# A change to a kernel

A Trainium2 kernel in raw Bass. Each change is traced through the code before it is run; then its result is given, and at the end why.

## The inputs

The reference program's inputs, by name, type and shape:

~~~text
x: float32 [50000, 96]
src: int32 [50000]
dst: int32 [50000]
edge_attr_32: float32 [50000, 32]
L0_gnn_W: float32 [96, 96]
L0_gnn_b: float32 [96]
L1_gnn_W1_msg: float32 [96, 96]
L1_gnn_W1_edge: float32 [32, 96]
L1_gnn_W1_root: float32 [96, 96]
L1_gnn_b1: float32 [96]
L1_gnn_W2_msg: float32 [96, 96]
L1_gnn_W2_edge: float32 [32, 96]
L1_gnn_W2_root: float32 [96, 96]
L1_gnn_b2: float32 [96]
L2_gnn_W: float32 [96, 96]
L2_gnn_b: float32 [96]
L3_gnn_W: float32 [96, 96]
L3_gnn_att_src: float32 [96]
L3_gnn_att_dst: float32 [96]
L3_gnn_bias: float32 [96]
~~~

## The kernel

This version passes the check below. Parts that the changes do not touch are left out, as marked.

~~~python
import numpy as np
import concourse.bass as bass
from concourse import mybir
from contextlib import ExitStack
F32 = mybir.dt.float32
I32 = mybir.dt.int32
F16 = mybir.dt.float16
ALU = mybir.AluOpType
ACT = mybir.ActivationFunctionType
D = 96
DE = 32
Q = 8
# ... lines 13 to 16 left out
K = 391
# ... lines 18 to 20 left out
NCH = (K + Q - 1) // Q
FIX = K
TR = EP + 128
YW = D + 2
COUNT, ROW = D, D + 1
BITS = 9
BIG = 1.0e38
FAR = 1 << 20
WHOLE = 1.5 * (1 << 23)
LN_EPS = 1e-5
MSG_EPS = 1e-7
# ... lines 32 to 37 stand in the diff
class Stage(ExitStack):
    def __init__(self, nc):
        super().__init__()
        self.nc, self.sems = nc, []
    def sem(self, name):
        self.sems.append(self.enter_context(self.nc.semaphore(name)))
        return self.sems[-1]
def tiles(c):
    return min(Q, K - c * Q) if c < NCH else 1
def cols(c):
    first = c * Q if c < NCH else FIX
    return slice(first, first + tiles(c))
def rows(table, c):
# ... lines 51 to 58 stand in the diff
    return slice(STARTS[c], STARTS[c + 1])
def part_of(table, c):
    if c < NL:
        return table[0:EP, :].rearrange("(p k) d -> p k d", p=128)[:, span(c), :]
    return table[EP:TR, :].rearrange("(p k) d -> p k d", k=1)
def sums_of(hist, c):
    return hist.rearrange("(p k) d -> p k d", p=128)[:, span(c), :]
# ... lines 66 to 94 stand in the diff
                                     ALU.mult, ALU.add)
            dve.drain()
def rounds(n, s, of):
    return (n - s + of - 1) // of
def clear(sp, sems):
    numbers = sorted(s.num for s in sems)
    firsts = [n for n in numbers if n - 1 not in numbers]
    lasts = [n for n in numbers if n + 1 not in numbers]
    for first, last in zip(firsts, lasts):
# ... lines 104 to 135 left out
def segment_kernel(nc, x, src_k, dst_ext, dst_before, starts, edge_k, W0, b0, W1m, W1e, W1r, b1, W2m, W2e, W2r, b2,
                   Wg, bg, Wa, att, ba, out):
    ctx = ExitStack()
    with ctx:
        def sb(name, shape, dt=F32):
            return ctx.enter_context(nc.sbuf_tensor(name, shape, dt))
        def sem(name):
            return ctx.enter_context(nc.semaphore(name))
# ... lines 144 to 153 left out
        k.sem = sem
        first, second, third, fourth, fifth = (ctx.enter_context(Stage(nc)) for _ in range(5))
        k.ident = sb("ident", [128, 128])
        k.before = sb("before", [128, 128])
# ... lines 158 to 173 left out
        k.through = sb("through", [D, 128])
# ... lines 175 to 186 left out
        layer1(nc, k, third, second, "a", t1, r1, h1, edge_k, W1e, (t2, r2), (W2m, W2r, b2))
        second.close()
        layer1(nc, k, fourth, third, "b", t2, r2, h1b, edge_k, W2e, (t3,), None)
# ... lines 190 to 194 left out
def numbering(nc, k, stage, src_k, dst_ext, x, xraw):
    EXACT = 3
    ctx = ExitStack()
    with ctx:
        def sb(name, shape, dt=F32):
            return ctx.enter_context(nc.sbuf_tensor("nu_" + name, shape, dt))
        def ps(name):
            return ctx.enter_context(nc.psum_tensor("nu_" + name, [128, 512], F32))
        def sem(name):
            return stage.sem("nu_" + name)
# ... lines 205 to 209 left out
        lasts = sb("lasts", [128, K])
# ... lines 211 to 251 left out
        block = ctx.enter_context(nc.Block())
        flat = lambda at: dst_ext[at:at + EP].rearrange("(p j) -> p j", p=128)
        @block.sync
        def _(sp):
# ... lines 256 to 269 left out
        def _(pool):
# ... lines 271 to 301 left out
        def _(dve):
# ... lines 303 to 313 left out
            dve.tensor_tensor(lasts[:, :], upto[:, :], last[:, :], ALU.subtract)
# ... lines 315 to 318 left out
            dve.scalar_tensor_tensor(g[:, :], k.dstf[:, :], offs[:, 0:1], lasts[:, :],
# ... lines 320 to 329 left out
            def amounts():
                dve.memset(g[:, :], 0.0)
                dve.tensor_tensor(fp[:, :], k.pid_k[:, :], offs[:, :], ALU.subtract)
                dve.tensor_tensor(t[:, :], k.next_same[:, :], lasts[:, :], ALU.mult)
# ... lines 334 to 337 left out
            def compress(b):
                step, a, z = 1 << b, amount[:, b % 2, :], amount[:, (b + 1) % 2, :]
# ... lines 340 to 345 left out
                dve.tensor_tensor(z[:, 0:K - step], z[:, 0:K - step], moving[:, step:K], ALU.bitwise_or)
# ... lines 347 to 374 left out
            for b in reversed(range(BITS)):
                step = 1 << b
                dve.copy_predicated(E[:, step:K][:, ::-1], moved[:, b, step:K][:, ::-1], E[:, 0:K - step][:, ::-1])
# ... lines 378 to 383 left out
        def _(act):
# ... lines 385 to 394 left out
        def _(pe):
# ... lines 396 to 410 left out
def entry(nc, k, stage, x, dst_before, starts, xs):
# ... lines 412 to 420 left out
    with ctx:
        def sb(name, shape, dt=F32):
            return ctx.enter_context(nc.sbuf_tensor("en_" + name, shape, dt))
        def ps(name, banks=1):
            return ctx.enter_context(nc.psum_tensor("en_" + name, [128, banks * 512], F32))
        def sem(name):
            return stage.sem("en_" + name)
# ... lines 428 to 440 left out
        after = sb("after", [128, 128])
# ... lines 442 to 454 left out
        width = 2 * HOT * KP
# ... lines 456 to 492 left out
        block = ctx.enter_context(nc.Block())
        @block.sync
        def _(sp):
# ... lines 496 to 514 left out
        def _(pool):
# ... lines 516 to 531 left out
        def _(dve):
# ... lines 533 to 599 left out
            def write_table(i, values):
                dve.tensor_copy(ti[:, 0:K], values)
# ... lines 602 to 605 left out
                dve.tensor_tensor(table[:, i, 0, 0:K], values, low_bits[:, :], ALU.subtract).then_inc(tabled, 1)
# ... lines 607 to 663 left out
        def _(act):
# ... lines 665 to 693 left out
        def _(pe):
# ... lines 695 to 722 left out
            for i in range(2 * TILES):
                if i % TILES == 0:
                    pe.wait_ge(tabled, i // TILES + 1)
                if i >= 2:
                    pe.wait_ge(looked, i - 1)
                tile = i % TILES
                for part in range(2):
                    done = pe.matmul(psL[i % 2][:, 0:KP], turned_hi[:, tile * 128:(tile + 1) * 128],
                                     table[:, i // TILES, part, :], start=part == 0, stop=part == 1)
# ... lines 732 to 738 stand in the diff
            return ctx.enter_context(nc.sbuf_tensor("l0_" + name, shape, dt))
        def ps(name, banks):
            return ctx.enter_context(nc.psum_tensor("l0_" + name, [128, banks * 512], F32))
        def sem(name):
            return stage.sem("l0_" + name)
        w0 = sb("w0", [D, D])
        b0r = sb("b0r", [128, D])
        no_head = sb("no_head", [128, 1])
        w = sb("w", [D + 1, 2 * D])
# ... lines 748 to 753 left out
        shift = sb("shift", [128, 2, Q])
        sT = sb("sT", [D, 2, Q * 128])
        xT = sb("xT", [D + 1, 2, Q * 128])
        tr_out = sb("tr_out", [128, 2, Q, 2 * D])
        psS, psX, psN, psP = ps("psS", 1), ps("psX", 1), ps("psN", 2), ps("psP", 4)
        N = psN[:, :].rearrange("p (q d) -> p q d", q=Q)
        P = psP[:, :].rearrange("p (b d) -> p b d", b=4)
        sums = psN[:, 512:512 + ROW]
        weights = sem("weights")
# ... lines 763 to 769 stand in the diff
        linked = sem("linked")
        carried = sem("carried")
        counted = sem("counted")
        turned_s = sem("turned_s")
        copied_s = sem("copied_s")
        mixed = sem("mixed")
        joined = sem("joined")
        measured = sem("measured")
        rooted = sem("rooted")
# ... lines 779 to 786 left out
        parts = lambda c: [range(a, min(a + HALF, width(c))) for a in range(0, width(c), HALF)]
        LAST = NL + 2
        block = ctx.enter_context(nc.Block())
        @block.sync
        def _(sp):
            clear(sp, old.sems)
            sp.dma_start(w0[:, :], W0).then_inc(weights, 16)
            sp.dma_start(w[0:D, 0:D], Wm).then_inc(weights, 16)
            sp.dma_start(w[0:D, D:2 * D], Wr).then_inc(weights, 16)
            sp.dma_start(w[D:D + 1, D:2 * D], b).then_inc(weights, 16)
            sp.dma_start(b0r[:, :], b0.to_broadcast([128, D])).then_inc(weights, 16)
            raw_rows = xraw.rearrange("(p c q) d -> p c q d", p=128, q=Q)
            def load_raw(c):
                s = c % SLOTS
                if c >= SLOTS:
# ... lines 802 to 817 stand in the diff
                    sp.wait_ge(taken, c + 1)
                    sp.dma_start(part_of(t1, c), tr_out[:, u, 0:n, 0:D]).then_inc(stored[u], 16)
                    sp.dma_start(part_of(r1, c), tr_out[:, u, 0:n, D:2 * D]).then_inc(stored[u], 16)
            for u in range(2):
                sp.wait_ge(stored[u], 32 * rounds(NL + 1, u, 2))
        @block.gpsimd
        def _(pool):
            for c in range(LATE, NCH + 1):
                for q in range(tiles(c)):
                    at = cols(c).start + q
                    pool.indirect_dma_start(k.O[:, at, :], None, x,
# ... lines 829 to 847 stand in the diff
        def _(dve):
            dve.memset(w[D:D + 1, 0:D], 0.0)
            dve.memset(xT[D:D + 1, :, :], 1.0).then_inc(ready, 1)
            dve.wait_ge(weights, 80)
            def chain(c):
                S = tile(c)
                if c < RAW:
                    dve.wait_ge(raw_in[c % SLOTS], 16 * (c // SLOTS + 1))
                    dve.memset(S[:, :, COUNT:YW], 1.0)
                    dve.tensor_tensor(S[:, :, 0:D], S[:, :, 0:D],
                                      k.raw_factor[:, span(c)].unsqueeze(2).to_broadcast([128, Q, D]), ALU.mult)
                else:
                    dve.wait_ge(gathered.of(c), gathered.by(c))
                    dve.tensor_copy(k.src[:, span(c)], S[:, :, ROW])
                dve.drain()
                for q in range(width(c)):
                    at = STARTS[c] + q
                    if at:
# ... lines 866 to 870 left out
                        done.then_inc(linked if q < width(c) - 1 else chained, 1)
            def close():
# ... lines 873 to 875 left out
                dve.tensor_tensor(F[:, 0, 0:ROW], F[:, 0, 0:ROW], sums, ALU.add).then_inc(chained, 1)
            def join(c):
                u, n, v = c % 2, width(c), inv[:, c % 4, 0:width(c)]
                block = STARTS[c] // Q if c < NL else NCH
                if c == NL or STARTS[c] % Q == 0:
# ... lines 881 to 889 left out
                dve.wait_ge(counted, c + 1)
# ... lines 891 to 896 left out
                for q in range(n):
                    at = STARTS[c] + q
                    last = dve.scalar_tensor_tensor(k.O[:, at, :], N[:, q, 0:D], inv[:, c % 4, q:q + 1],
                                                    k.O[:, at, :], ALU.mult, ALU.add)
                last.then_inc(joined, 1)
                dve.drain()
                norm_stats(dve, lambda q: k.O[:, STARTS[c] + q, :], n, st, mv, u, measured)
            def factors(c):
                u, n = c % 2, width(c)
                dve.wait_ge(rooted, c + 1)
                dve.reciprocal(rstd[:, u, 0:n], rstd[:, u, 0:n])
# ... lines 908 to 922 stand in the diff
            dve.drain()
            dve.tensor_tensor(k.nidx[:, FIX:FIX + 1], no_head[:, :], k.nidx[:, FIX:FIX + 1], ALU.add)
        @block.scalar
        def _(act):
            def count(c):
                act.wait_ge(chained, c + 1)
                if c >= 4:
                    act.wait_ge(joined, c - 3)
                act.activation(inv[:, c % 4, 0:width(c)], tile(c)[:, :, COUNT], ACT.Sqrt).then_inc(counted, 1)
# ... lines 932 to 935 left out
            def apply(c):
                act.wait_ge(factored, c + 1)
                own = lambda q: k.O[:, STARTS[c] + q, :]
                norm_apply(act, own, own, rstd, shift, c % 2, width(c)).then_inc(normed, 1)
            def copy(c, i, psum, to, turned, multiplied, copied):
                part = parts(c)[i]
                lanes = slice(part[0] * 128, (part[-1] + 1) * 128)
                act.wait_ge(turned, fours(c) + i + 1)
# ... lines 944 to 960 left out
            for t in range(LAST + 1):
                for i in range(2):
                    if t >= 2 and i < len(parts(t - 2)):
                        copy(t - 2, i, psX, xT, turned_x, multiplied, copied_x)
                    if t < NL + 1 and i < len(parts(t)):
                        copy(t, i, psS, sT, turned_s, mixed, copied_s)
                if t < NL + 1:
                    count(t)
# ... lines 969 to 974 left out
        def _(pe):
            pe.wait_ge(ready, 1)
            pe.wait_ge(weights, 80)
            def turn_half(c, i, psum, tile_of, copied, turned):
                part = parts(c)[i]
                if c + i:
                    pe.wait_ge(copied, fours(c) + i)
                turn(pe, psum, lambda q: tile_of(part[q]), len(part), k.ident).then_inc(turned, 1)
            def turn_s(c, i):
                pe.wait_ge(chained, c + 1)
                turn_half(c, i, psS, lambda q: tile(c)[:, q, 0:D], copied_s, turned_s)
            def turn_x(c, i):
                pe.wait_ge(normed, c + 1)
                turn_half(c, i, psX, lambda q: k.O[:, STARTS[c] + q, :], copied_x, turned_x)
            def mix(c):
                pe.wait_ge(copied_s, fours(c + 1))
                if c >= 1:
                    pe.wait_ge(joined, c)
                for q in range(width(c)):
                    last = pe.matmul(N[:, q, 0:D], sT[:, c % 2, q * 128:(q + 1) * 128], w0[:, :], start=True, stop=True)
                last.then_inc(mixed, 1)
            def multiply(c):
                pe.wait_ge(copied_x, fours(c + 1))
                if c >= 1:
                    pe.wait_ge(taken, c)
                for q in range(width(c)):
                    last = pe.matmul(P[:, q // 2, q % 2 * 2 * D:(q % 2 + 1) * 2 * D],
# ... lines 1002 to 1008 stand in the diff
                for i in range(2):
                    if t >= 2 and i < len(parts(t - 2)):
                        turn_x(t - 2, i)
                    if t < NL + 1 and i < len(parts(t)):
                        turn_s(t, i)
                if t >= 2:
                    multiply(t - 2)
                if t < NL + 1:
                    mix(t)
def layer1(nc, k, stage, old, name, table, root_rows, hist, edge_k, We, to, node):
    first = name == "a"
    SLOTS = 4
    HELD = 3
    PACK = Q // 2
    ctx = ExitStack()
    with ctx:
        def sb(tag, shape, dt=F32):
            return ctx.enter_context(nc.sbuf_tensor(f"l1{name}_{tag}", shape, dt))
        def ps(tag, banks):
            return ctx.enter_context(nc.psum_tensor(f"l1{name}_{tag}", [128, banks * 512], F32))
        def sem(tag):
            return stage.sem(f"l1{name}_{tag}")
# ... lines 1031 to 1034 left out
        edge = sb("edge", [PACK * DE, 2, 128])
# ... lines 1036 to 1046 left out
            mv = sb("mv", [128, 2, Q, 2])
            lg = sb("lg", [128, 2, Q])
            rstd = sb("rstd", [128, 2, Q])
            shift = sb("shift", [128, 2, Q])
            m, leaked = (ps(tag, 2)[:, :].rearrange("p (q d) -> p q d", q=Q)[:, :, 0:D] for tag in ("psM", "psL"))
            t_out = sb("t_out", [128, 2, Q, 2 * D])
        WAYS = 1 if first else 2
        psE = [ps(f"psE{u}", 2) for u in range(WAYS)]
        E = [half[:, :].rearrange("p (q d) -> p q d", q=Q) for half in psE]
        weights = sem("weights")
# ... lines 1057 to 1063 stand in the diff
        edged = sem("edged")
        if first:
            added = sem("added")
        chained = sem("chained")
        linked = sem("linked")
        ends_turned = sem("ends_turned")
        ends_chained = sem("ends_chained")
        carried = sem("carried")
        joined = sem("joined")
        stored = [sem(f"stored{u}") for u in range(2)]
# ... lines 1074 to 1080 left out
        V = lambda c: E[STARTS[c] // Q % WAYS][:, STARTS[c] % Q:STARTS[c] % Q + width(c), 0:D]
        LAST = NL + 1
        block = ctx.enter_context(nc.Block())
        @block.sync
        def _(sp):
            clear(sp, old.sems)
            sp.wait_ge(blank, 1)
            for i in range(PACK):
                sp.dma_start(we[i * DE:(i + 1) * DE, i * D:(i + 1) * D], We).then_inc(weights, 16)
            if first:
                Wm, Wr, b = node
                sp.dma_start(w[0:D, 0:D], Wm).then_inc(weights, 16)
# ... lines 1093 to 1102 stand in the diff
            def store(c):
                u, n = c % 2, width(c)
                if first:
                    sp.wait_ge(taken_t, c + 1)
                    sp.dma_start(part_of(to[0], c), t_out[:, u, 0:n, :]).then_inc(stored[u], 16)
                    sp.wait_ge(taken_r, c + 1)
                    sp.dma_start(part_of(to[1], c), r_out[:, u, 0:n, :]).then_inc(stored[u], 16)
                else:
                    sp.wait_ge(weighted, c + 1)
# ... lines 1112 to 1127 stand in the diff
            for u in range(2):
                sp.wait_ge(stored[u], (32 if first else 16) * rounds(NL + 1, u, 2))
# ... lines 1130 to 1147 stand in the diff
        def _(dve):
            dve.memset(we[:, :], 0.0).then_inc(blank, 1)
            if first:
                dve.memset(w[D:D + 1, 0:D], 0.0)
                dve.memset(xT[D:D + 1, :], 1.0)
            dve.memset(chain_out[:, 0:1], 0.0).then_inc(ready, 1)
            def chain(c):
                S = tile(c)
# ... lines 1156 to 1162 stand in the diff
                else:
                    if c == 0:
                        dve.tensor_copy(S[:, 0, :], by[:, 0, :])
                    dve.drain()
                for q in range(width(c)):
                    at = STARTS[c] + q
                    if at:
                        if q and at > 1:
                            dve.wait_ge(linked, links(c, q - 1))
# ... lines 1172 to 1174 left out
                        done.then_inc(linked if q < width(c) - 1 else chained, 1)
# ... lines 1176 to 1187 left out
            def join(c):
# ... lines 1189 to 1192 left out
                if c < NL:
                    for q in range(n):
                        at = STARTS[c] + q
# ... lines 1196 to 1200 left out
                if first:
                    for q in range(n):
                        last = dve.scalar_tensor_tensor(r[:, q, :], r[:, q, :], LEAK, r[:, q, :], ALU.mult, ALU.max)
                    last.then_inc(joined, 1)
                else:
                    dve.scalar_tensor_tensor(leaked[:, 0:n, :], r, LEAK, r, ALU.mult, ALU.max).then_inc(joined, 1)
                    dve.drain()
                    dve.tensor_tensor(k.O[:, span(c), :], k.O[:, span(c), :], leaked[:, 0:n, :], ALU.add)
                    dve.drain()
                    norm_stats(dve, lambda q: k.O[:, STARTS[c] + q, :], n, st, mv, c % 2, measured)
            def factors(c):
                dve.wait_ge(rooted, c + 1)
                norm_shift(dve, mv, rstd, shift, c % 2, width(c), factored)
            def weigh(c):
                u, n = c % 2, width(c)
                dve.wait_ge(exped, c + 1)
# ... lines 1217 to 1226 stand in the diff
                if not first and t >= NL:
                    weigh(t - 1)
                if t == NL:
# ... lines 1230 to 1237 stand in the diff
        @block.scalar
        def _(act):
            if not first:
                act.preload_act_table_set("natural_log_exp_and_others")
            act.wait_ge(ready, 1)
            def copy(c):
                act.wait_ge(turned, c + 1)
                if c >= 1:
                    act.wait_ge(multiplied, c)
# ... lines 1247 to 1260 left out
            def apply(c):
                u, n = c % 2, width(c)
                act.wait_ge(factored, c + 1)
                own = lambda q: k.O[:, STARTS[c] + q, :]
# ... lines 1265 to 1275 left out
                    if t >= 1:
                        take(t - 1)
                    if t < NL + 1:
                        copy(t)
                elif t >= 1:
                    root(t - 1)
                    apply(t - 1)
        @block.tensor
        def _(pe):
# ... lines 1285 to 1296 stand in the diff
                    if not first:
                        pe.matmul(V(c)[:, a:a + n, :], k.ident[:, :], tile(c)[:, a:a + n, :], start=True, stop=False,
                                  skip_group_check=True)
                    pe.wait_ge(edge_in[at // 4], 16 * (STARTS[c] // Q + 1))
                    mine = we[:, at % PACK * D:(at % PACK + n) * D].rearrange("p (q d) -> p q d", q=n)
                    pe.matmul(V(c)[:, a:a + n, :], edge[:, at // PACK, :], mine,
                              start=first, stop=True, skip_group_check=not first).then_inc(edged, 1)
            def close():
                pe.wait_ge(chained, NL)
# ... lines 1306 to 1308 left out
            def turn_rows(c):
                pe.wait_ge(joined, c + 1)
# ... lines 1311 to 1321 left out
            for t in range(LAST + 1):
                if first and t >= 1:
                    multiply(t - 1)
                for c in entering(t + 1):
# ... lines 1326 to 1330 left out
def layer2(nc, k, stage, old, table, hist, t4, Wg, bg, Wa, att, ba):
    SLOTS = 3
    W2 = 2 * D
    ctx = ExitStack()
    with ctx:
        def sb(name, shape, dt=F32):
            return ctx.enter_context(nc.sbuf_tensor("l2_" + name, shape, dt))
        def ps(name, banks):
            return ctx.enter_context(nc.psum_tensor("l2_" + name, [128, banks * 512], F32))
        def sem(name):
            return stage.sem("l2_" + name)
# ... lines 1342 to 1359 left out
        W4 = D + 2
        PACK = 5
        P0 = psP[:, 0:PACK * W4].rearrange("p (q d) -> p q d", q=PACK)
        P1 = psP[:, 512:512 + (Q - PACK) * W4].rearrange("p (q d) -> p q d", q=Q - PACK)
        sums = psT[:, 512:512 + W2]
        def parts(n):
            return [(0, min(n, PACK), P0)] + ([(PACK, n, P1)] if n > PACK else [])
        weights = sem("weights")
        ready = sem("ready")
# ... lines 1369 to 1375 stand in the diff
        carried = sem("carried")
        copied = sem("copied")
        inverted = sem("inverted")
        joined = sem("joined")
        turned_v = sem("turned_v")
        copied_v = sem("copied_v")
        mixed = sem("mixed")
        added = sem("added")
        measured = sem("measured")
# ... lines 1385 to 1395 left out
        LAST = NL + LATE + 5
        block = ctx.enter_context(nc.Block())
        @block.sync
        def _(sp):
            clear(sp, old.sems)
            sp.dma_start(wg[0:D, :], Wg).then_inc(weights, 16)
            sp.dma_start(wg[D:D + 1, :], bg).then_inc(weights, 16)
            sp.dma_start(w4[0:D, 0:D], Wa).then_inc(weights, 16)
            sp.dma_start(att_in[:, :], att).then_inc(weights, 16)
# ... lines 1405 to 1413 stand in the diff
                    sp.dma_start(part_of(t4, c), t_out[:, u, 0:n, :]).then_inc(stored[u], 16)
            for u in range(2):
                sp.wait_ge(stored[u], 16 * rounds(NL + 1, u, 2))
# ... lines 1417 to 1434 stand in the diff
        def _(dve):
            dve.memset(w4[D:D + 1, :], 0.0).then_inc(ready, 1)
            dve.memset(vT[D:D + 1, :], 1.0)
            dve.memset(xT[D:D + 1, :], 1.0).then_inc(ready, 1)
            dve.wait_ge(set_up, 1)
            dve.tensor_copy(waT[:, :], psT[0:D, 0:D]).then_inc(widened, 1)
            dve.wait_ge(set_up, 2)
            dve.tensor_copy(w4[0:D, D:D + 2], psX[0:D, 0:2]).then_inc(widened, 1)
            def chain(c):
                S = tile(c)
                dve.wait_ge(gathered.of(c), gathered.by(c))
                dve.drain()
                for q in range(width(c)):
                    at = STARTS[c] + q
                    if at:
# ... lines 1450 to 1454 left out
                        done.then_inc(linked if q < width(c) - 1 else chained, 1)
            def close():
# ... lines 1457 to 1460 left out
                dve.tensor_tensor(F[:, 0, :], F[:, 0, :], carry[:, :], ALU.add).then_inc(chained, 1)
# ... lines 1462 to 1465 left out
            def join(c):
# ... lines 1467 to 1469 left out
                if c < NL:
                    for q in range(n):
                        at = STARTS[c] + q
# ... lines 1473 to 1476 left out
                last.then_inc(joined, 1)
            def measure(c):
                u, n = c % 2, width(c)
                dve.wait_ge(mixed, c + 1)
                dve.tensor_tensor(k.O[:, span(c), :], k.O[:, span(c), :], N[:, 0:n, 0:D], ALU.add).then_inc(added, 1)
                dve.drain()
                norm_stats(dve, lambda q: k.O[:, STARTS[c] + q, :], n, st, mv, u, measured)
# ... lines 1484 to 1489 left out
            for t in range(LAST + 1):
# ... lines 1491 to 1494 left out
                for c in entering(t):
# ... lines 1496 to 1505 left out
        def _(act):
            def invert(c):
                u, n = c % 2, width(c)
                v = inv[:, u, 0:n, :]
                act.wait_ge(chained, c + 1)
# ... lines 1511 to 1526 left out
            def apply(c):
                act.wait_ge(factored, c + 1)
                own = lambda q: k.O[:, STARTS[c] + q, :]
# ... lines 1530 to 1560 left out
        def _(pe):
# ... lines 1562 to 1567 left out
            def turn_v(c):
                pe.wait_ge(joined, c + 1)
# ... lines 1570 to 1572 left out
            def mix(c):
                pe.wait_ge(copied_v, c + 1)
                if c >= 1:
                    pe.wait_ge(added, c)
# ... lines 1577 to 1579 left out
            def turn_x(c):
# ... lines 1581 to 1583 left out
                turn(pe, psX, lambda q: k.O[:, STARTS[c] + q, :], width(c), k.ident).then_inc(turned_x, 1)
            def multiply(c):
                pe.wait_ge(copied_x, c + 1)
                if c >= 1:
                    pe.wait_ge(taken, c)
                for a, z, P in parts(width(c)):
                    for q in range(a, z):
                        last = pe.matmul(P[:, q - a, :], xT[:, q * 128:(q + 1) * 128], w4[:, :],
                                         start=True, stop=True)
                last.then_inc(multiplied, 1)
            for t in range(LAST + 1):
                for c in due(t - 4, LATE):
# ... lines 1596 to 1602 stand in the diff
                for c in due(t - 3, LATE):
                    turn_x(c)
                for c in due(t - 1, LATE):
                    mix(c)
def layer3(nc, k, stage, t4, hist, out):
    SLOTS = 4
    W3 = D + 1
    SCORE, TOP = D, D + 1
    ctx = ExitStack()
    with ctx:
        def sb(name, shape, dt=F32):
            return ctx.enter_context(nc.sbuf_tensor("l3_" + name, shape, dt))
        def ps(name):
            return ctx.enter_context(nc.psum_tensor("l3_" + name, [128, 512], F32))
        def sem(name):
            return stage.sem("l3_" + name)
# ... lines 1619 to 1638 left out
        e_out = sb("e_out", [128, 3, Q, D])
        st = sb("st", [128, Q, 6])
        mv = sb("mv", [128, 2, Q, 2])
        rstd = sb("rstd", [128, 2, Q])
        shift = sb("shift", [128, 2, Q])
        psR, psX, psF, psK = ps("psR"), ps("psX"), ps("psF"), ps("psK")
        ex = psK[:, 0:2 * 4 * Q].rearrange("p (u i q) -> p u i q", u=2, i=4)
        share = psK[:, 2 * 4 * Q:2 * 6 * Q].rearrange("p (u i q) -> p u i q", u=2, i=2)
        psY = ctx.enter_context(nc.psum_tensor("l3_psY", [128, 1024], F32))
# ... lines 1648 to 1654 stand in the diff
        started = sem("started")
        scored = sem("scored")
        exped = sem("exped")
        chained = sem("chained")
        linked = sem("linked")
        diagonal = sem("diagonal")
        spread_top = sem("spread_top")
        maxed = sem("maxed")
        weighted = sem("weighted")
# ... lines 1664 to 1668 left out
        joined = sem("joined")
# ... lines 1670 to 1675 left out
        scattered = [k.sem(f"l3_scattered{u}") for u in range(2)]
        tile = lambda c: place(G, c) if c < NL else F[:, :, :]
        LAST = NL + 1
        block = ctx.enter_context(nc.Block())
        @block.sync
        def _(sp):
            for t in range(NL + 2):
                if t < NL + 1:
                    if t >= 2:
# ... lines 1685 to 1709 stand in the diff
                u = c % 2
                pool.wait_ge(normed, c + 1)
                for q in range(width(c)):
                    at = STARTS[c] + q
                    pool.indirect_dma_start(out, bass.IndirectOffsetOnAxis(k.nidx[:, at:at + 1], 0),
# ... lines 1715 to 1723 stand in the diff
            for u in range(2):
                pool.wait_ge(scattered[u], 16 * sum(width(c) for c in range(u, NL + 1, 2)))
        @block.vector
        def _(dve):
            dve.memset(ones[:, :], 1.0)
            dve.memset(top[:, 0:1], 0.0)
            dve.tensor_tensor(fixed[:, :], k.own[:, FIX, 1:2], k.has_dead[:, :], ALU.mult).then_inc(fixed_ready, 1)
            dve.tensor_tensor(own_score[:, :], k.own[:, :, 0], k.own[:, :, 1], ALU.add)
            dve.tensor_tensor(to_score[:, :], k.own[:, 0:K, 1], k.lastok[:, :], ALU.mult)
# ... lines 1733 to 1743 left out
            def score(c):
                u, at, n = c % 2, STARTS[c], width(c)
# ... lines 1746 to 1749 left out
                dve.wait_ge(gathered.of(c), gathered.by(c))
# ... lines 1751 to 1771 left out
            def chain(c):
# ... lines 1773 to 1779 left out
                for q in range(width(c)):
                    if c or q:
                        if c and not q:
                            dve.wait_ge(chained, c)
                        elif STARTS[c] + q > 1:
# ... lines 1785 to 1788 left out
                        done.then_inc(linked if q < width(c) - 1 else chained, 1)
# ... lines 1790 to 1807 left out
            def close():
# ... lines 1809 to 1812 left out
                dve.scalar_tensor_tensor(F[:, 0, 0:W3], F[:, 0, 0:W3], diag[:, 0:1], psF[:, 0:W3],
                                         ALU.mult, ALU.add).then_inc(chained, 1)
                dve.drain()
            def weigh(c):
                u, n = c % 2, width(c)
                dve.wait_ge(exped, c + 1)
                dve.wait_ge(chained, c + 1)
# ... lines 1820 to 1828 left out
            def join(c):
# ... lines 1830 to 1839 left out
                dve.tensor_tensor(mine, neighbours[:, 0:n, :], mine, ALU.add).then_inc(joined, 1)
# ... lines 1841 to 1868 left out
        def _(act):
# ... lines 1870 to 1883 left out
            def tanh(c):
                u, n = c % 2, width(c)
                act.wait_ge(joined, c + 1)
# ... lines 1887 to 1893 left out
            def apply(c):
                u, n = c % 2, width(c)
                act.wait_ge(factored, c + 1)
                norm_apply(act, lambda q: e_out[:, c % 3, q, :], lambda q: k.O[:, STARTS[c] + q, :], rstd, shift, u, n)\
# ... lines 1898 to 1909 left out
        def _(pe):
# ... lines 1911 to 1917 left out
            pe.wait_ge(chained, NL)
            pe.matmul(psF[:, 0:W3], XT[:, :], tile(NL - 1)[:, width(NL - 1) - 1, 0:W3], start=True, stop=True)\
              .then_inc(carried, 1)
def kernel(**inputs):
# ... lines 1922 to 1944 left out
    args = [put("x_pad", x), put("src_k", src.reshape(128, K)), put("dst_ext", dst_ext),
            put("dst_before", dst_ext[0:EP:K].reshape(128, 1)), put("starts", starts), put("edge_k", by_tile(attr))]
# ... lines 1947 to 1952 left out
~~~

## The check

Each version is built for the chip and then run in the instruction-level simulator with its race detector on. The run must end, and the outputs must be finite and agree with the reference within bounds. A version can fail by a data race, a semaphore race, a deadlock, NaN or inf, wrong values, a read of memory that it has not written, or a refusal by the build. The simulator fills memory that was never written with NaN and refuses most reads of bytes that still belong to an earlier tile.

## Change 1, to the kernel above

~~~diff
--- before.py
+++ after.py
@@ -32,6 +32,8 @@
 LEAK = 0.01
 LEAK_ATT = 0.2
 LATE_COL = (NCH - 1) * Q
+HALF = Q // 2
+SPLIT = 4
 assert N_NODES == N_EDGES and (NCH - 1) * Q < K <= NCH * Q and K < 1 << BITS
 class Kept:
     pass
@@ -51,8 +53,11 @@
     if c < NCH:
         return table[0:EP, :].rearrange("(p k) d -> p k d", p=128)[:, cols(c), :]
     return table[EP:TR, :].rearrange("(p k) d -> p k d", k=1)
-STARTS = [b * Q for b in range(NCH - 1)] + [NCH * Q - 8, NCH * Q - 4, NCH * Q - 2, K, K + 1]
+STARTS = [b * Q for b in range(NCH - 1 - SPLIT)]
+STARTS += [b * Q + h for b in range(NCH - 1 - SPLIT, NCH - 1) for h in (0, HALF)]
+STARTS += [NCH * Q - 8, NCH * Q - 4, NCH * Q - 2, K, K + 1]
 NL = len(STARTS) - 2
+TAIL = NL - 2
 def width(c):
     return STARTS[c + 1] - STARTS[c]
 def span(c):
@@ -66,29 +71,44 @@
 def place(G, c):
     slot, first = STARTS[c] // Q % G.shape[1], STARTS[c] % Q
     return G[:, slot, first:first + width(c), :]
+def place_of(c, slots):
+    return STARTS[c] // Q % slots, STARTS[c] % Q // HALF
+def holder(tile):
+    return max(c for c in range(NL) if STARTS[c] <= tile)
 def fours(c):
     return sum((width(i) + 3) // 4 for i in range(c))
+class Places:
+    def __init__(self, sem, name, slots):
+        self.slots = slots
+        self.sems = {(s, h): sem(f"{name}{s}_{h}") for s in range(slots) for h in range(2)}
+    def of(self, c):
+        return self.sems[place_of(c, self.slots)]
+    def among(self, c, first=0):
+        return [i for i in range(first, c + 1) if place_of(i, self.slots) == place_of(c, self.slots)]
+    def stores(self, c):
+        return 16 * len(self.among(c))
+    def last_stores(self):
+        lasts = {place_of(c, self.slots): c for c in range(TAIL - 1)}
+        return [(self.of(c), self.stores(c)) for c in lasts.values()]
 class Landed:
     def __init__(self, k, name, slots, first=0):
         self.first = first
-        self.slots = [k.sem(f"{name}_gathered{s}") for s in range(slots)]
-        self.late = [k.sem(f"{name}_late{c}") for c in range(NCH, NL)]
+        self.places = Places(k.sem, f"{name}_gathered", slots)
+        self.late = [k.sem(f"{name}_late{c}") for c in range(TAIL, NL)]
     def of(self, c):
-        return self.slots[c % len(self.slots)] if c < NCH else self.late[c - NCH]
+        return self.places.of(c) if c < TAIL else self.late[c - TAIL]
     def by(self, c):
-        return 16 * ((c - self.first) // len(self.slots) * Q + width(c)) if c < NCH else 16 * width(c)
+        return 16 * sum(width(i) for i in self.places.among(c, self.first)) if c < TAIL else 16 * width(c)
 def entering(step):
-    return range(NCH - 1, NL) if step == NCH - 1 else range(step, min(step + 1, NCH - 1))
+    return range(TAIL - 1, NL) if step == TAIL - 1 else range(step, min(step + 1, TAIL - 1))
 def due(step, late):
     return [step] if 0 <= step < NL else [NL] if step == NL + late else []
 def links(c, q):
     return STARTS[c] + q - c
-def kept_before(s, slots):
-    return sum(c % slots == s for c in range(NCH - 1))
 def select_head(dve, k, F, tile, w):
     dve.tensor_scalar(F[:, 0, 0:w], F[:, 0, 0:w], k.head_early[:, 0:1], None, ALU.mult)
     dve.drain()
-    for c in range(NCH - 1, NL):
+    for c in range(TAIL - 1, NL):
         for q in range(width(c)):
             at = STARTS[c] + q
             dve.scalar_tensor_tensor(F[:, 0, 0:w], tile(c)[:, q, 0:w], k.dead[:, at:at + 1], F[:, 0, 0:w],
@@ -732,7 +752,6 @@
                 done.then_inc(spread, 1)
 def layer0(nc, k, stage, old, x, xraw, xs, hist, t1, r1, W0, b0, Wm, Wr, b):
     SLOTS = 4
-    HALF = Q // 2
     ctx = ExitStack()
     with ctx:
         def sb(name, shape, dt=F32):
@@ -763,7 +782,7 @@
         gathered = Landed(k, "l0", SLOTS, RAW)
         raw_in = [sem(f"raw_in{s}") for s in range(SLOTS)]
         placed = [k.sem(f"l0_placed{c}") for c in range(LATE, NCH + 1)]
-        kept = [sem(f"kept{s}") for s in range(SLOTS)]
+        kept = Places(sem, "kept", SLOTS)
         headed = k.sem("l0_headed")
         ready = sem("ready")
         chained = sem("chained")
@@ -802,16 +821,16 @@
                     sp.wait_ge(turned_s, fours(c - SLOTS + 1))
                     sp.wait_ge(counted, c - SLOTS + 1)
                     sp.wait_ge(chained, c - SLOTS + 2)
-                    sp.wait_ge(kept[s], 16 * (c // SLOTS))
+                    sp.wait_ge(kept.of(c - SLOTS), kept.stores(c - SLOTS))
                 sp.dma_start(tile(c)[:, :, 0:D], raw_rows[:, c, :, :]).then_inc(raw_in[s], 16)
             for c in range(SLOTS):
                 load_raw(c)
             for t in range(LAST + 1):
                 if t >= 2 and t + 2 < RAW:
                     load_raw(t + 2)
-                if t < NCH - 1:
+                if t < TAIL - 1:
                     sp.wait_ge(chained, t + 1)
-                    sp.dma_start(sums_of(hist, t), tile(t)).then_inc(kept[t % SLOTS], 16)
+                    sp.dma_start(sums_of(hist, t), tile(t)).then_inc(kept.of(t), 16)
                 c = t - 2
                 if c >= 0:
                     u, n = c % 2, width(c)
@@ -829,19 +848,19 @@
                                             bass.IndirectOffsetOnAxis(k.nidx[:, at:at + 1], 0))\
                         .then_inc(placed[c - LATE], 16)
             for c in range(RAW, NL):
-                s = c % SLOTS
-                if SLOTS <= c < NCH:
-                    pool.wait_ge(turned_s, fours(c - SLOTS + 1))
-                    pool.wait_ge(counted, c - SLOTS + 1)
-                    pool.wait_ge(chained, c - SLOTS + 2)
-                    pool.wait_ge(kept[s], 16 * (c // SLOTS))
+                if STARTS[c] >= SLOTS * Q:
+                    held = holder(STARTS[c] - SLOTS * Q)
+                    pool.wait_ge(turned_s, fours(held + 1))
+                    pool.wait_ge(counted, held + 1)
+                    pool.wait_ge(chained, held + 2)
+                    pool.wait_ge(kept.of(held), kept.stores(held))
                 for q in range(width(c)):
                     at = STARTS[c] + q
                     pool.indirect_dma_start(tile(c)[:, q, :], None, xs,
                                             bass.IndirectOffsetOnAxis(k.src[:, at:at + 1], 0))\
                         .then_inc(gathered.of(c), 16)
-            for s in range(SLOTS):
-                pool.wait_ge(kept[s], 16 * kept_before(s, SLOTS))
+            for stored_sums, count in kept.last_stores():
+                pool.wait_ge(stored_sums, count)
             pool.indirect_dma_start(F[:, 0, :], None, hist, bass.IndirectOffsetOnAxis(k.hrow[:, 0:1], 0))\
                 .then_inc(headed, 16)
         @block.vector
@@ -908,15 +927,15 @@
                 dve.drain()
                 norm_shift(dve, mv, rstd, shift, u, n, factored)
             for t in range(LAST + 1):
-                if t < NCH:
+                if t < TAIL:
                     chain(t)
                 if 1 <= t < NL + 2:
                     join(t - 1)
                     factors(t - 1)
-                if t == NCH - 1:
-                    for c in range(NCH, NL):
+                if t == TAIL - 1:
+                    for c in range(TAIL, NL):
                         chain(c)
-                if t == NCH:
+                if t == TAIL:
                     close()
             dve.tensor_scalar(no_head[:, :], k.has_dead[:, :], -float(FAR), float(FAR), ALU.mult, ALU.add)
             dve.scalar_tensor_tensor(k.nidx[:, 0:K], k.dead[:, :], float(FAR), k.nidx[:, 0:K], ALU.mult, ALU.add)
@@ -1002,7 +1021,7 @@
                                      xT[:, c % 2, q * 128:(q + 1) * 128], w[:, :], start=True, stop=True)
                 last.then_inc(multiplied, 1)
             for t in range(LAST + 1):
-                if t == NCH:
+                if t == TAIL:
                     pe.wait_ge(chained, NL)
                     pe.matmul(sums, k.carry_from[:, :], tile(NL - 1)[:, width(NL - 1) - 1, 0:ROW],
                               start=True, stop=True).then_inc(carried, 1)
@@ -1057,7 +1076,7 @@
         blank = sem("blank")
         ready = sem("ready")
         gathered = Landed(k, f"l1{name}", SLOTS)
-        kept = [sem(f"kept{s}") for s in range(SLOTS)]
+        kept = Places(sem, "kept", SLOTS)
         edge_in = [sem(f"edge_in{u}") for u in range(2)]
         rows_in = [sem(f"rows_in{s}") for s in range(HELD)]
         headed = k.sem(f"l1{name}_headed")
@@ -1093,10 +1112,11 @@
                 sp.dma_start(w[0:D, D:2 * D], Wr).then_inc(weights, 16)
                 sp.dma_start(w[D:D + 1, D:2 * D], b).then_inc(weights, 16)
             def load(c):
-                for h in range(2) if c < NCH else []:
-                    if c >= 1:
-                        sp.wait_ge(edged, 2 * (c - 1) + h + 1)
-                    sp.dma_start(edge[:, h, :], edge_k[c, h]).then_inc(edge_in[h], 16)
+                block, half = divmod(STARTS[c], Q)
+                for h in (half // HALF,) if TAIL - 1 > c >= NCH - 1 - SPLIT else range(2) if c < TAIL else ():
+                    if block >= 1:
+                        sp.wait_ge(edged, 2 * (block - 1) + h + 1)
+                    sp.dma_start(edge[:, h, :], edge_k[block, h]).then_inc(edge_in[h], 16)
                 if c >= HELD:
                     sp.wait_ge(turned if first else joined, c - HELD + 1)
                 sp.dma_start(R[:, c % HELD, 0:width(c), :], part_of(root_rows, c)).then_inc(rows_in[c % HELD], 16)
@@ -1112,16 +1132,16 @@
                     sp.dma_start(part_of(to[0], c), t_out[:, u, 0:n, :]).then_inc(stored[u], 16)
             def keep(h):
                 sp.wait_ge(chained, h + 1)
-                sp.dma_start(sums_of(hist, h), tile(h)).then_inc(kept[STARTS[h] // Q % SLOTS], 16)
+                sp.dma_start(sums_of(hist, h), tile(h)).then_inc(kept.of(h), 16)
             load(0)
             for t in range(LAST + 1):
-                if t < NCH:
+                if t < TAIL:
                     load(t + 1)
-                if t < NCH - 1:
+                if t < TAIL - 1:
                     keep(t)
-                if t == NCH - 1:
+                if t == TAIL - 1:
                     load(NL - 1)
-                if t == NCH:
+                if t == TAIL:
                     load(NL)
                 if t >= 1:
                     store(t - 1)
@@ -1130,18 +1150,18 @@
         @block.gpsimd
         def _(pool):
             for c in range(NL):
-                s = c % SLOTS
-                if SLOTS <= c < NCH:
-                    pool.wait_ge(joined, c - SLOTS + 1)
-                    pool.wait_ge(chained, c - SLOTS + 2)
-                    pool.wait_ge(kept[s], 16 * (c // SLOTS))
+                if STARTS[c] >= SLOTS * Q:
+                    held = holder(STARTS[c] - SLOTS * Q)
+                    pool.wait_ge(joined, held + 1)
+                    pool.wait_ge(chained, held + 2)
+                    pool.wait_ge(kept.of(held), kept.stores(held))
                 for q in range(width(c)):
                     at = STARTS[c] + q
                     pool.indirect_dma_start(tile(c)[:, q, :], None, table,
                                             bass.IndirectOffsetOnAxis(k.src[:, at:at + 1], 0))\
                         .then_inc(gathered.of(c), 16)
-            for s in range(SLOTS):
-                pool.wait_ge(kept[s], 16 * kept_before(s, SLOTS))
+            for stored_sums, count in kept.last_stores():
+                pool.wait_ge(stored_sums, count)
             pool.indirect_dma_start(F[:, 0, :], None, hist, bass.IndirectOffsetOnAxis(k.hrow[:, 0:1], 0))\
                 .then_inc(headed, 16)
         @block.vector
@@ -1156,7 +1176,7 @@
                 by = S if first else V(c)
                 if first:
                     dve.wait_ge(gathered.of(c), gathered.by(c))
-                dve.wait_ge(edged, fours(c + 1 if c < NCH else NL))
+                dve.wait_ge(edged, fours(c + 1 if c < TAIL else NL))
                 if first:
                     dve.tensor_tensor(S, S, V(c), ALU.add).then_inc(added, 1)
                     dve.drain()
@@ -1217,10 +1237,10 @@
                 dve.scalar_tensor_tensor(t_out[:, u, 0:n, D:2 * D], m[:, 0:n, :], MSG_EPS, t_out[:, u, 0:n, 0:D],
                                          ALU.add, ALU.mult).then_inc(weighted, 1)
             for t in range(LAST + 1):
-                if t < NCH:
+                if t < TAIL:
                     chain(t)
-                if not first and t == NCH - 1:
-                    for c in range(NCH, NL):
+                if not first and t == TAIL - 1:
+                    for c in range(TAIL, NL):
                         chain(c)
                 if not first and t >= 1:
                     factors(t - 1)
@@ -1230,8 +1250,8 @@
                     close()
                 if t < NL + 1:
                     join(t)
-                if first and t == NCH - 1:
-                    for c in range(NCH, NL):
+                if first and t == TAIL - 1:
+                    for c in range(TAIL, NL):
                         chain(c)
                 if not first and 1 <= t < NL:
                     weigh(t - 1)
@@ -1285,12 +1305,9 @@
             pe.wait_ge(weights, 16 * PACK + 48 if first else 16 * PACK)
             pe.wait_ge(ready, 1)
             def edges(c):
-                if first:
-                    if 1 <= c < NCH:
-                        pe.wait_ge(added, c)
-                else:
-                    if WAYS <= c < NCH:
-                        pe.wait_ge(chained, c - WAYS + 1)
+                if WAYS * Q <= STARTS[c] < K:
+                    pe.wait_ge(added if first else chained, holder(STARTS[c] - WAYS * Q) + 1)
+                if not first:
                     pe.wait_ge(gathered.of(c), gathered.by(c))
                 for a in range(0, width(c), 4):
                     n, at = min(4, width(c) - a), STARTS[c] % Q + a
@@ -1369,7 +1386,7 @@
         set_up = sem("set_up")
         widened = sem("widened")
         gathered = Landed(k, "l2", SLOTS)
-        kept = [sem(f"kept{s}") for s in range(SLOTS)]
+        kept = Places(sem, "kept", SLOTS)
         headed = k.sem("l2_headed")
         chained = sem("chained")
         linked = sem("linked")
@@ -1405,9 +1422,9 @@
             sp.wait_ge(ready, 1)
             sp.dma_start(w4[D:D + 1, 0:D], ba).then_inc(weights, 16)
             for t in range(LAST + 1):
-                if t < NCH - 1:
+                if t < TAIL - 1:
                     sp.wait_ge(chained, t + 1)
-                    sp.dma_start(sums_of(hist, t), tile(t)).then_inc(kept[t % SLOTS], 16)
+                    sp.dma_start(sums_of(hist, t), tile(t)).then_inc(kept.of(t), 16)
                 for c in due(t - 4, LATE):
                     u, n = c % 2, width(c)
                     sp.wait_ge(taken, c + 1)
@@ -1417,18 +1434,18 @@
         @block.gpsimd
         def _(pool):
             for c in range(NL):
-                s = c % SLOTS
-                if SLOTS <= c < NCH:
-                    pool.wait_ge(joined, c - SLOTS + 1)
-                    pool.wait_ge(chained, c - SLOTS + 2)
-                    pool.wait_ge(kept[s], 16 * (c // SLOTS))
+                if STARTS[c] >= SLOTS * Q:
+                    held = holder(STARTS[c] - SLOTS * Q)
+                    pool.wait_ge(joined, held + 1)
+                    pool.wait_ge(chained, held + 2)
+                    pool.wait_ge(kept.of(held), kept.stores(held))
                 for q in range(width(c)):
                     at = STARTS[c] + q
                     pool.indirect_dma_start(tile(c)[:, q, :], None, table,
                                             bass.IndirectOffsetOnAxis(k.src[:, at:at + 1], 0))\
                         .then_inc(gathered.of(c), 16)
-            for s in range(SLOTS):
-                pool.wait_ge(kept[s], 16 * kept_before(s, SLOTS))
+            for stored_sums, count in kept.last_stores():
+                pool.wait_ge(stored_sums, count)
             pool.indirect_dma_start(F[:, 0, :], None, hist, bass.IndirectOffsetOnAxis(k.hrow[:, 0:1], 0))\
                 .then_inc(headed, 16)
         @block.vector
@@ -1596,7 +1613,7 @@
                     multiply(c)
                 for c in due(t - 1, LATE):
                     turn_v(c)
-                if t == NCH:
+                if t == TAIL:
                     pe.wait_ge(chained, NL)
                     pe.matmul(sums, k.carry_from[:, :], tile(NL - 1)[:, width(NL - 1) - 1, :], start=True, stop=True)\
                       .then_inc(carried, 1)
@@ -1648,7 +1665,7 @@
         psB = ctx.enter_context(nc.psum_tensor("l3_psB", [128, 1024], F32))
         tanhs, neighbours = (half[:, :].rearrange("p (q d) -> p q d", q=Q)[:, :, 0:D] for half in (psY, psB))
         gathered = Landed(k, "l3", SLOTS)
-        kept = [sem(f"kept{s}") for s in range(SLOTS)]
+        kept = Places(sem, "kept", SLOTS)
         rows_in = [sem(f"rows_in{u}") for u in range(2)]
         headed = k.sem("l3_headed")
         fixed_ready = sem("fixed_ready")
@@ -1685,25 +1702,25 @@
                         sp.wait_ge(mixed, t - 1)
                     sp.dma_start(H[:, t % 2, 0:width(t), :], part_of(t4, t)).then_inc(rows_in[t % 2], 16)
                 c = t - 1
-                if 0 <= c < NCH - 1:
+                if 0 <= c < TAIL - 1:
                     sp.wait_ge(chained, c + 1)
-                    sp.dma_start(sums_of(hist, c), tile(c)).then_inc(kept[STARTS[c] // Q % SLOTS], 16)
+                    sp.dma_start(sums_of(hist, c), tile(c)).then_inc(kept.of(c), 16)
         @block.gpsimd
         def _(pool):
             def gather(c):
-                s = c % SLOTS
-                if SLOTS <= c < NCH:
-                    pool.wait_ge(joined, c - SLOTS + 1)
-                    pool.wait_ge(chained, c - SLOTS + 2)
-                    pool.wait_ge(kept[s], 16 * (c // SLOTS))
+                if STARTS[c] >= SLOTS * Q:
+                    held = holder(STARTS[c] - SLOTS * Q)
+                    pool.wait_ge(joined, held + 1)
+                    pool.wait_ge(chained, held + 2)
+                    pool.wait_ge(kept.of(held), kept.stores(held))
                 for q in range(width(c)):
                     at = STARTS[c] + q
                     pool.indirect_dma_start(tile(c)[:, q, :], None, t4,
                                             bass.IndirectOffsetOnAxis(k.src[:, at:at + 1], 0))\
                         .then_inc(gathered.of(c), 16)
             def head():
-                for s in range(SLOTS):
-                    pool.wait_ge(kept[s], 16 * kept_before(s, SLOTS))
+                for stored_sums, count in kept.last_stores():
+                    pool.wait_ge(stored_sums, count)
                 pool.indirect_dma_start(F[:, 0, :], None, hist, bass.IndirectOffsetOnAxis(k.hrow[:, 0:1], 0))\
                     .then_inc(headed, 16)
             def scatter(c):
@@ -1715,9 +1732,9 @@
                                             k.O[:, at, :], None, bounds_check=NP - 1,
                                             oob_is_err=False).then_inc(scattered[u], 16)
             for t in range(NL + 3):
-                for c in range(NCH - 1, NL) if t == NCH - 1 else range(t, min(t + 1, NCH - 1)):
+                for c in entering(t):
                     gather(c)
-                if t == NCH:
+                if t == TAIL:
                     head()
                 if t >= 2:
                     scatter(t - 2)
~~~

### Trace

**Step 1. Hunks in order.**
- Constants: adds HALF=4, SPLIT=4.
- STARTS gains half chunks; TAIL=NL-2 is new.
- `Places`, `place_of`, `holder`, `Landed`: semaphores keyed by (slot, half). `entering` and `select_head` move to TAIL.
- layer0: `kept` becomes Places; raw-load and gather waits, head waits, and the steps of chain, close and carry matmul change.
- layer1: `kept`, edge loads, gather waits, `edged` wait, chain steps, `edges` waits on PSUM psE.
- layer2: `kept`, stores, gather waits, carry step.
- layer3: `kept`, stores, gather waits, head step.

**Step 2. Numbers.** K=391, Q=8, NCH=49. Formerly NL=51, with tail chunks 48, 49, 50 at 384, 388, 390. Now `range(44)` gives 0..344. Chunks 44..51 start at 352, 356, 360, 364, 368, 372, 376, 380. Chunk 52 starts at 384 (width 4), 53 at 388 (2), 54 at 390 (1), and 55 is the head at 391. The list has 57 entries, so NL=55 and TAIL=53. TAIL-1=52 plays the part of old 48, and `entering(52)` is 52..54. `select_head` walks columns 384..390 as before.

**Step 3. Linked counts.** Does `links` survive halves? Each chunk gives width-1 linked increments except chunk 0, which lacks one. After (c, q-1) the total is STARTS[c]-c+q-1, exactly `links(c, q - 1)`. Each chunk gives one `chained`, including width-1 chunk 54.

**Step 4. Gathered semaphores.** Full chunks and first halves use (slot,0); second halves use (slot,1). With 4 slots, chunk 44 counts 0,4,...,44 (in layer0 from RAW), and chunk 45 alone is on (0,1): target 16*4. Could gather 44 raise the count that chain(40) awaits? Gather 44 waits `chained` at held+2=42, so chain(40) has passed. Chunk 52 on (0,0) follows chunk 44 through `chained` 46. Chunks 53 and 54 have their own late semaphores. In layer2 (3 slots), chunks 45 and 51 share (2,1): held for 51 is `holder(356)`=45, and its target is 16*8. The counts agree.

**Step 5. Overwriting a slot.** With SLOTS=4:
- c=45: `holder(324)`=40, the whole old tile.
- c=46: `holder(328)`=41.
- c=52: `holder(352)`=44; `chained` 46 covers chunk 45's read of chunk 44's last column.
- c=53: `holder(356)`=45; `chained` 47 covers chunk 46's read.
- c=54: `holder(358)`=45.

In layer2, c=52, 53, 54 give 46, 47, 47, and block 45 shares slot 0 with block 48. The former code left chunks past the first tail one unwaited; here they must wait, since only chunk 52's half is covered by 44. They do.

**Step 6. Kept stores.** `stores(40)` is 11*16, `stores(44)` 12*16, `stores(45)` 16. Can two stores be in flight on one semaphore, which the Trainium skill's DMA page warns makes partial counts misleading? Store 44 reads a tile whose gather waited on `kept` of 40, so no. Layer2's store 51 similarly follows store 45. `last_stores` takes c in `range(52)`, precisely the stores issued under `t < TAIL - 1` (layer3: `c < TAIL - 1`). The head gather therefore waits for all of hist. For raw loads, `kept.stores(c - SLOTS)` equals old 16*(c//4) for full chunks. RAW is unseen.

**Step 7. layer1 edge loads.** For c<44 both halves load with block=c, as before. c=44 has block 44, h=0 and waits edged 2*43+1=87; c=45 has h=1 and waits 88. PE awaits `edge_in[at // 4]` at 16*45 for these. c=51 is block 47, h=1, waiting 94, the increment from chunk 49. c=52 loads both halves of block 48, waiting 95 and 96, which are chunks 50 and 51. Chunks 53 and 54 load no edge; they read half 1 at `at`=4 and 6, `edge_in[1]` at 16*49. Load(53) comes at t=52 by `t < TAIL`, load(54) in the same step, load(55) at t=53. Every row is loaded once, in order.

**Step 8. psE reuse.** Eight rows of 128 fp32 make two banks, four rows each, so halves lie in separate banks. Layer a: c=45 waits added `holder(348)+1`=44, meaning block 43 was read; c=46 waits 45, c=47 46, c=52 51, c=53 and 54 52. Does c=54's write in bank 1 collide with the Vector read of chunk 53 in the same bank? `fours(c + 1 if c < TAIL else NL)` makes chunk 53 wait for all 99 edge matmuls, which closes it. For c=52 only bank 0 is read while bank 1 is written. Layer b has two ways: c=48 waits chained 45, c=49 46, c=52 49, c=53 and 54 50, each the previous holder of that way and half. The bank-wide clear from `start=True` precedes each accumulating matmul directly on PE, so no open sum is lost; finished rows keep their data.

**Step 9. New stall?** PE step 51 issues edges(52..54). In layer a, chunk 53 needs added 52, from chain(51). Chain(51) needs edges(51), issued in PE step 50, and join(50). The SP load of chunk 52's second half needs edged 96, also from edges(51). Ordinary chunks already had edges(t+1) waiting on chain(t). No cycle appears in printed lines. The calls in lines 1326-1330 are left out.

**Step 10. layer0 PSUM and turning.** A half chunk has one `parts` entry and `fours` counts one, so turned and copied targets match. `mix` waits joined c. At t=53 the carry matmul writes `sums` in psN's second bank; rows 4..7 there were last used by chunk 43, and mix(52) had waited joined 52. Mix(53) uses bank 0. PE waits chained 55, supplied by the Vector tail at t=52 after join(51) and factors(51), which need PE work up to step 52 only.

**Step 11. layer2 and layer3 timing.** In layer2, turn_v(52) precedes the carry and is four rows wide. `parts(4)` yields P0 only, so `last` exists. Gather 53 needs joined 48, several steps behind the chain at 52. In layer3 the head at t=53 waits keep(51), issued at SP t=52 after mixed 51; previously keep(47) followed mixed 47 at t=48, the same lag. Scatter counts use `width(c)`. Left-out schedules cannot be checked.

**Step 12. Space.** No buffer grows. Landed adds 4+4+4+3+4=19 kernel-long semaphores and `kept` adds three or four per layer. The skill gives 256 per core; the full total is not printed, so a refusal stays a small possibility. Names such as `l0_gathered0_1` and `l1a_kept0_1` are distinct.

**Step 13. Weighing.** No printed line yields a fault. The riskiest new access is the separate overwrite of half slots by chunks 52 to 54, closed by `held = holder(STARTS[c] - SLOTS * Q)` with `kept.stores(held)`. What remains is an unseen NCH-based step or the semaphore total. The forecast is a pass.

Verdict before the run: it passes the check (chance of passing: 83 in 100).

### Result

The version passed the check. It also gave the right result on a Trainium2 chip.

## Why change 1 passed

A near version failed with a data race:

~~~text
PsumBankConflict: PSUM bank conflict (core 0): PE WRITE(l1a_psE0) and the earlier DVE READ(l1a_psE0) both use PSUM bank 7, partitions 0-31, and nothing orders them: the earlier instruction is DVE instruction #4369 and engine PE is only synchronized with DVE instructions through #4368.
Prior Instruction I-19186 : DVE TensorTensor wait:S[l1a_edged]>=96 out=[dt.float32@l1a_G_set+2688:[[3072, 128], [1, 384]]] in=[dt.float32@l1a_G_set+2688:[[3072, 128], [1, 384]], dt.float32@l1a_psE0_set+512:[[1024, 128], [128, 4], [1, 96]]] op=AluOpType.add  update:S[l1a_added]++1
[cut]
~~~

From that version to this one:

~~~diff
--- before.py
+++ after.py
@@ -1306,5 +1306,5 @@
             pe.wait_ge(ready, 1)
             def edges(c):
-                if WAYS * Q <= STARTS[c] < NCH * Q - HALF:
+                if WAYS * Q <= STARTS[c] < K:
                     pe.wait_ge(added if first else chained, holder(STARTS[c] - WAYS * Q) + 1)
                 if not first:
~~~

The easiest place to break was reuse of `psE` by the tail chunks in the first `layer1`. With halves, chunk 51 (start 380) owns the second bank of block 47, and chunks 53 (388) and 54 (390) write that bank next. `if WAYS * Q <= STARTS[c] < K:` makes both wait `added` at `holder(380)+1` and `holder(382)+1`, both 52, so chunk 51's add has finished.

The near version stopped at `NCH * Q - HALF`, which is 388, so 53 and 54 had no such wait. Chunk 52 waits only 51, for the other bank. The message fits: the DVE add waits `edged>=96`, which is `fours(52)`; it writes offset 2688 of `l1a_G` (slot 3, row 4) and reads `l1a_psE0` from element 512, four rows of 96. That is chunk 51. The PE writer is likely chunk 53; the part of the message shown names no PE instruction.

In the kernel before the change, chunks 49 and 50 also skipped the wait. There chunk 48's wait for `added` 48 covered chunk 47, whose single add read both banks.

The rule is in the message and the Trainium skill's PSUM page: a TensorE write and a VectorE read of one bank and quadrant must be ordered. The near version on a chip: not run.

The trace in hindsight. The forecast was right. Step 8 decided it: it set the two banks apart and gave waits of 51 for chunk 52 and 52 for chunks 53 and 54, the very wait the near version lacked. Recounting the chunk starts, the `holder` values, the `edged` targets (87, 94, 95, 96, 99), the store counts and the 19 added semaphores gives the same numbers. 

Step 13 ranked the gather overwrite as riskiest, while the near run broke in `psE`. Steps 9 and 11 leaned on left-out schedules, step 6 on an unseen `RAW`, and step 12 could not form the semaphore total. The pass settles those for this build and the checked run.

To carry over. When chunks are split so that one PSUM buffer's banks are released by separate reads, check for every later writer, the narrow tail chunks included, that its wait reaches the last reader of its own bank; a wait by an earlier chunk may cover only the other bank.
